# A change to a kernel

A Trainium2 kernel in Tile. Each change is traced through the code before it is run; then its result is given, and at the end why.

## The inputs

The reference program's inputs, by name, type and shape:

~~~text
x: float32 [4, 1024, 256]
ctx_768: float32 [4, 77, 192]
L0_attn_w_attn: float32 [768, 256]
L0_attn_w_proj: float32 [256, 256]
L0_xattn_Wq: float32 [256, 1024]
L0_xattn_Wk: float32 [192, 1024]
L0_xattn_Wv: float32 [192, 1024]
L0_xattn_Wo: float32 [1024, 256]
L0_xattn_bo: float32 [256]
L0_ffn_w_gate: float32 [1024, 256]
L0_ffn_w_up: float32 [1024, 256]
L0_ffn_w_down: float32 [256, 1024]
L1_attn_W: float32 [784, 256]
L1_xattn_Wq: float32 [256, 512]
L1_xattn_Wk: float32 [192, 512]
L1_xattn_Wv: float32 [192, 512]
L1_xattn_Wo: float32 [512, 256]
L1_xattn_bo: float32 [256]
L1_ffn_w_gate: float32 [704, 256]
L1_ffn_w_up: float32 [704, 256]
L1_ffn_w_down: float32 [256, 704]
~~~

## The kernel

This version passes the check below. Parts that the changes do not touch are left out, as marked.

~~~python
import math
from collections import deque
from contextlib import ExitStack
import numpy as np
import ml_dtypes
import concourse.bass as bass
import concourse.tile as tile
from concourse import mybir
from concourse._compat import with_exitstack
F32 = mybir.dt.float32
F32R = mybir.dt.float32r
BF = mybir.dt.bfloat16
I32 = mybir.dt.int32
AF = mybir.ActivationFunctionType
ALU = mybir.AluOpType
AX = mybir.AxisListType
PSUM = bass.MemoryType.PSUM
DRAM = bass.MemoryType.DRAM
B, T, C = 4, 1024, 256
NT = T // 128
H = 16
D = 16
NEG = -30000.0
ABS_ACT = (1, 5)
def const_arrays():
    bf = ml_dtypes.bfloat16
    c = {}
    c["ident"] = np.eye(128, dtype=np.float32)
    c["identb"] = np.eye(128).astype(bf)
    q = np.arange(128)[:, None]
    k = np.arange(128)[None, :]
    c["maskb"] = np.where(k > q, NEG, 0.0).astype(bf)
    c["maskTb"] = np.ascontiguousarray(c["maskb"].T)
    c["tri"] = np.where(q <= k, 1.0, 0.0).astype(np.float32)
    dl = np.zeros((2, 96, T))
    dl[:, 0:3] = 1.0
    t = np.arange(T) % 128
    for r in range(63):
        dl[0, 15 + r] = t == r + 1
        dl[1, 15 + r] = t == r + 65
    dl[0, 78] = t >= 64
    c["dl0"] = dl.astype(bf)
    dr = np.zeros((96, 4, 2, 128))
    ind = np.zeros((96, 4, 32))
    for p in range(3):
        for h in range(4):
            dr[3 + p * 4 + h, h] = -1.0
            ind[3 + p * 4 + h, h] = 1.0
    for r in range(63):
        dr[15 + r] = np.where(np.arange(128) % 64 < r + 1, NEG, 0.0)
    dr[78] = NEG
    c["dr0"] = dr.reshape(96, 1024).astype(bf)
    c["ind"] = ind.reshape(96, 128).astype(bf)
    start = 2.0 ** (-(2.0 ** (-(math.log2(H) - 3))))
    sl = np.array([start * start**i for i in range(H)], dtype=np.float32)
    parts = []
    r = sl.astype(np.float64)
    for _ in range(3):
        p = r.astype(bf)
        parts.append(p)
        r = r - p.astype(np.float64)
    pos = np.arange(T)
    hi = (pos // 8 * 8).astype(np.float64)
    lo = (pos % 8).astype(np.float64)
    rq = np.zeros((H, 12, T), np.float64)
    rk = np.zeros((H, 14, T), np.float64)
    for h in range(H):
        r = 0
        for p in parts:
            s = float(p[h])
            for w in (hi, lo):
                rq[h, r], rk[h, r] = s, w
                rq[h, r + 1], rk[h, r + 1] = w, -s
                r += 2
        rk[h, 12:] = 1.0
    c["alq"] = np.ascontiguousarray(rq.reshape(4, 4, 12, 2, 512).transpose(2, 0, 3, 1, 4)).astype(bf)
    c["alk"] = np.ascontiguousarray(rk.transpose(1, 0, 2)).astype(bf)
    return c
NF0, NP0, NS0 = 10, 8, 30
NS1 = (95, 76, 85)
class Kern:
    MAGIC = 12582912.0
    LAG0, LAG1 = 2, 2
    GQ, NQ = (2, 2, 2, 2), (12, 12, 12, 12)
    NW = ((25, 25, 38, 38),) * 4
    def const(self, *names):
        for nm, dt in names:
            t = self.cp.tile([96 if nm == "ind" else 128, 128], dt, name=nm)
            self.nc.sync.dma_start(t, self.c[nm])
            setattr(self, nm, t)
    XU = (("L0_xattn", 0), ("L0_xattn", 1), ("L1_xattn", 0))
    def __init__(self, ctx, tc, ins, out, consts, nb=B):
        self.tc, self.nc = tc, tc.nc
        nc = self.nc
        self.i, self.c, self.out = ins, consts, out
        self.nb = nb
        self.cp = ctx.enter_context(tc.tile_pool(name="cp", bufs=1))
        self.sb = ctx.enter_context(tc.tile_pool(name="sb", bufs=1))
        self.ps = ctx.enter_context(tc.tile_pool(name="ps", bufs=1, space=PSUM))
        self.dr = ctx.enter_context(tc.tile_pool(name="dr", bufs=1, space=DRAM))
        self.n = 0
        self.const(("ident", F32))
        for nm, w, v in (("mhalf", NT, -0.5), ("ones", 128, 1.0), ("eps1", 1, 1e-7), ("magic", 1, self.MAGIC)):
            t = self.cp.tile([128, w], F32, name=nm)
            nc.gpsimd.memset(t, v)
            setattr(self, nm, t)
        self.X = {}
        self.absn = 0
        self.phase, self.turn = 0, {}
        self.xs = {}
        self.ready = {}
        self.w1 = None
        self.drn = 0
    BUFS = {"X": 4, "V": 4, "QS": 2, "KS": 2, "P": 4, "ot": 2, "q4s": 2, "qr": 2, "VsJ": 4, "wst": 2, "E": 2, "kh": 1, "qp": 2, "g_ew": 2}
    BANKS = (
        {"S": (0, 1), "M": (2, 3), "M0": (0, 1, 2, 3), "Q": (2, 3), "U": (0,), "D": (0, 1), "O": (7,), "T": (4, 5, 6), "W": (4, 5, 6)},
        {"S": (0, 1), "Q": (2, 3), "U": (2, 3), "D": (2, 3), "O": (7,), "T": (4, 5, 6), "W": (4, 5, 6), "TB": (0, 1, 2, 3), "WB": (0, 1, 2, 3)},
    )
    XL = {"xX": "yTh", "R2": "yTl", "M0": "WAh", "M1": "WAl", "U0": "qp", "U1": "qp", "E": "V", "xph": "qr", "xpl": "qr"}
    FL = (
        None,
        {"xn": "ot", "xX": "QS", "E": "V", "xph": "y0", "xpl": "y1", "wst": "P", "kh": "KS", "q4s": "VsJ", "ps": 0},
        {"xn": "DL0", "xX": "QS", "E": "V", "xph": "WAh", "xpl": "WAl", "wst": "P", "kh": "yTh", "q4s": "VsJ", "ps": 1},
        {"xn": "DL1", "xX": "KS", "E": "V", "xph": "qp", "xpl": "qp", "wst": "P", "kh": "yTl", "q4s": "VsJ", "ps": 1},
    )
    @staticmethod
    def lane(alt):
        return ("TB", "WB") if (alt or {}).get("ps") else ("T", "W")
    def t(self, shape, dt, tag, alt=None):
        self.n += 1
        tag = (alt or {}).get(tag, tag)
        if tag[0] == "_":
            return self.sb.tile(shape, dt, tag=tag, name=f"s{tag}_{self.n}", bufs=2)
        return self.sb.tile(shape, dt, tag=tag, name=f"{tag}_{self.n}", bufs=self.BUFS.get(tag, 1))
    def p(self, tag):
        self.n += 1
        banks = self.BANKS[self.phase][tag]
        self.turn[banks] = self.turn.get(banks, -1) + 1
        k = banks[self.turn[banks] % len(banks)]
        return self.ps.tile([128, 512], F32, tag=f"B{k}", name=f"{tag}_{self.n}", bufs=1)
    def load_x(self, b, src):
        v = src.rearrange("(g t p) c -> g p t c", g=2, p=128)
        for g in range(2):
            self.X[b, g] = self.t([128, 4, C], F32, "X")
            self.nc.sync.dma_start(self.X[b, g], v[g])
    def store_x(self, b, dst, g, t0=0, n=4):
        v = dst.rearrange("(g t p) c -> g p t c", g=2, p=128)
        self.nc.sync.dma_start(v[g][:, t0 : t0 + n], self.X[b, g][:, t0 : t0 + n])
    def xt(self, b, i):
        return self.X[b, i // 4][:, i % 4, :]
    def split_sb(self, h, l, src, eng=None):
        nc = self.nc
        nc.scalar.activation(h, src, AF.Copy)
        (eng or nc.vector).tensor_tensor(l, src, h.bitcast(F32), ALU.subtract)
    evac_hl = split_sb
    def mm3(self, out, a, b, first=True, last=True):
        nc = self.nc
        seq = []
        for (ah, al), (bh, bl) in zip(a, b):
            seq += [(ah, bh), (ah, bl), (al, bh)]
        for n, (x, y) in enumerate(seq):
            nc.tensor.matmul(out, x, y, start=first and n == 0, stop=last and n == len(seq) - 1)
    def stats(self, x):
        nc = self.nc
        n = x.shape[1]
        st = self.t([128, 4, 6], F32, "_lnst")[:, :n]
        mv = self.t([128, 4, 2], F32, "_lnmv")[:, :n]
        for i in range(n):
            nc.vector.bn_stats(st[:, i, :], x[:, i, :])
        for i in range(n):
            nc.vector.bn_aggr(mv[:, i, :], st[:, i, :])
        rs = self.t([128, 4], F32, "_lnrs")[:, :n]
        v = self.t([128, 4], F32, "_lnv")[:, :n]
        w = self.t([128, 4], F32, "_lnw")[:, :n]
        nc.gpsimd.tensor_scalar(v, mv[:, :, 1], 1e-5, 0.0, ALU.add, ALU.add)
        nc.gpsimd.tensor_tensor(rs, v, self.mhalf[:, :n], ALU.pow)
        nc.gpsimd.tensor_tensor(w, rs, rs, ALU.mult)
        nc.gpsimd.tensor_tensor(w, w, v, ALU.mult)
        nc.gpsimd.tensor_scalar(w, w, -0.5, 1.5, ALU.mult, ALU.add)
        nc.gpsimd.tensor_tensor(rs, rs, w, ALU.mult)
        nc.gpsimd.tensor_scalar(w, mv[:, :, 0], -1.0, 1.0, ALU.mult, ALU.mult)
        return rs, w
    def ln(self, b, g, src=None, t0=0, n=4, alt=None):
        nc = self.nc
        xn = self.t([128, n if alt else 4, C], F32, "xn", alt)[:, :n]
        if src is None:
            x = self.X[b, g][:, t0 : t0 + n]
        else:
            x = xn
            nc.sync.dma_start(x, src.rearrange("(g t p) c -> g p t c", g=2, p=128)[g])
        rs, mb = self.stats(x)
        for i in range(n):
            nc.gpsimd.tensor_scalar(xn[:, i, :], x[:, i, :], mb[:, i : i + 1], rs[:, i : i + 1], ALU.add, ALU.mult)
        return xn
    def xT(self, xn, h, l, tag="T"):
        n = xn.shape[1]
        for c in range(2):
            ps = self.p(tag)
            for j in range(n):
                self.nc.tensor.transpose(ps[:, j * 128 : (j + 1) * 128], xn[:, j, c * 128 : (c + 1) * 128], self.ident)
            self.evac_hl(h[:, c, :], l[:, c, :], ps[:, : n * 128])
    def prep_w(self, src, n, name, scale_cols=None):
        nc = self.nc
        d = self.dr.tile([2, 128, 2, n], F32, name=name)
# ... lines 205 to 216 left out
    def load_w(self, d, n):
        h = self.t([128, 2, n], F32R, "WAh")
        l = self.t([128, 2, n], F32R, "WAl")
        self.nc.sync.dma_start(h.bitcast(F32), d[0])
        self.nc.sync.dma_start(l.bitcast(F32), d[1])
        return h, l
    def qkv(self, src, wd, nw, gl=None, w=None):
# ... lines 224 to 227 left out
        for c in range(2):
            self.n += 1
            dr.append(self.dr.tile([8, 128, T], BF, tag=f"dr{c}", name=f"dr{c}_{self.n}", bufs=2))
        for half in range(2):
            xn = self.ln(None, half, src, alt={"xn": "X"} if self.phase == 0 else None)
            V.append(self.t([128, 4, H * 17 + 15], F32, "V"))
            vv.append(V[half][:, :, 0 : H * 17].rearrange("p t (h e) -> p t h e", e=17))
            nc.gpsimd.memset(V[half][:, :, H * 17 :], 0.0)
            nc.gpsimd.memset(vv[half][:, :, :, 16:17], 1.0)
            h = self.t([128, 2, 512], F32R, "yTh")
            l = self.t([128, 2, 512], F32R, "yTl")
            self.xT(xn, h, l, "Q")
            yield
            hs = slice(half * 512, (half + 1) * 512)
            for c in range(2):
                pt = self.t([128, 6, 512], BF, "qp")
                for s in range(2):
                    ps = self.p("Q")
                    o = s * 256 + c * 128
                    self.mm3(ps, [(wh[:, k, o : o + 128], wl[:, k, o : o + 128]) for k in range(2)], [(h[:, k, :], l[:, k, :]) for k in range(2)])
                    r = self.t([128, 512], F32, "qr")
                    nc.scalar.activation(pt[:, 5 * s], ps, AF.Copy)
                    nc.vector.tensor_tensor(r, ps, pt[:, 5 * s], ALU.subtract)
                    nc.gpsimd.tensor_scalar(pt[:, 1 + 3 * s], r, 1.0, 1.0, ALU.mult, ALU.mult)
                    nc.gpsimd.tensor_tensor(pt[:, 2 + s], r, pt[:, 1 + 3 * s], ALU.subtract)
                    yield
                d = dr[c]
                nc.sync.dma_start(d[1:7, :, hs].rearrange("t p n -> p t n"), pt)
                nc.sync.dma_start(d[0::7, :, hs].rearrange("t p n -> p t n"), pt[:, 0::5])
            n = 256 if gl is None else 272
            for e in range(4):
                ps = self.p("Q")
                i = half * 4 + e
                tk = slice(e * 128, (e + 1) * 128)
                self.mm3(ps[:, :n], [(h[:, k, tk], l[:, k, tk]) for k in range(2)], [(wh[:, k, 512 : 512 + n], wl[:, k, 512 : 512 + n]) for k in range(2)])
                nc.scalar.activation(vv[half][:, e, :, 0:16], ps[:, :256].rearrange("p (h e) -> p h e", h=H), AF.Copy)
                if gl is not None:
                    nc.scalar.activation(gl[:, i, :], ps[:, 256:272], AF.Copy)
                yield
        return V, dr
    def stacks(self, g, dr, alibi):
        nc = self.nc
        QS = self.t([110, 2, 4, 512], BF, "QS")
        KS = self.t([110, 4, T], BF, "KS")
        c, o = g // 2, (g % 2) * 4
        for st, t0 in ((QS, (1, 0)), (KS, (4, 5))):
            for r in range(2):
                v = dr[c][t0[r] : t0[r] + 3].rearrange("t (d h) n -> (t d) h n", h=8)[:, o : o + 4, :]
                if st is KS:
                    nc.sync.dma_start(KS[r * 48 : r * 48 + 48], v)
                else:
                    for a in range(2):
                        nc.sync.dma_start(QS[r * 48 : r * 48 + 48, a], v[:, :, a * 512 : a * 512 + 512])
        if alibi:
            nc.sync.dma_start(QS[96:108], self.c["alq"][:, g])
            nc.sync.dma_start(KS[96:110], self.c["alk"][:, g * 4 : g * 4 + 4, :])
        return QS, KS
    def prep_a0(self):
        self.wa0 = self.prep_w(self.i["L0_attn_w_attn"], 768, "wa0", 256)
        self.const(("identb", BF), ("maskb", BF), ("maskTb", BF))
    def prep_p0(self):
        self.wp0 = self.prep_w(self.i["L0_attn_w_proj"], 256, "wp0")
        self.const(("tri", F32), ("ind", BF))
        yield
    def a0_max(self, st, mt, tag="M"):
        nc = self.nc
        QS, KS = st
        def unit(pieces, diag, out):
            S = self.p(tag)
            n = len(pieces)
            w = pieces[0][3] - pieces[0][2]
            st_ = 512 // n
            Sv = S.rearrange("p (n k) -> p n k", n=n)
            for x, (hh, i, k0, k1) in enumerate(pieces):
                nc.tensor.matmul(Sv[:, x, 0:w], QS[:108, i // 4, hh, i % 4 * 128 : i % 4 * 128 + 128], KS[:108, hh, k0:k1], start=x == 0, stop=not diag and x == n - 1)
            if diag:
                r = self.maskb if n == 1 else self.maskb.unsqueeze(1).to_broadcast([128, n, 128])
                o = Sv[:, 0, w - 128 : w] if n == 1 else Sv[:, :, w - 128 : w]
                nc.tensor.matmul(o, self.identb, r, start=False, stop=True)
            nc.vector.tensor_reduce(out, Sv[:, :, 0:w], AX.X, ALU.max)
        for part in range(2):
            b0 = part * 4
            yield unit([(hh, b0, part * 512, part * 512 + 128) for hh in range(4)], True, mt[:, :, b0])
            for p in range(2):
                yield unit([(p * 2 + e, b0 + 1, part * 512, part * 512 + 256) for e in range(2)], True, mt[:, p * 2 : p * 2 + 2, b0 + 1])
            for i in (2, 3):
                for hh in range(4):
                    yield unit([(hh, b0 + i, part * 512, part * 512 + (i + 1) * 128)], True, mt[:, hh, b0 + i : b0 + i + 1])
            if part == 0:
                self.a0_put_max(st, mt, 0)
        for i in range(4, 8):
            for hh in range(4):
                yield unit([(hh, i, 0, 512)], False, mt[:, hh, 4 + i : 5 + i])
        nc.vector.tensor_tensor(mt[:, :, 4:8], mt[:, :, 4:8], mt[:, :, 8:12], ALU.max)
        self.a0_put_max(st, mt, 1)
    def a0_put_max(self, st, mt, part):
        nc = self.nc
        ps = self.p("M")
        m8 = self.t([128, 4, 4], F32, "_m8")
        nc.vector.tensor_scalar(m8, mt[:, :, part * 4 : part * 4 + 4], -1.0, None, ALU.mult)
        nc.tensor.transpose(ps[:16, :128], m8.rearrange("p h i -> p (h i)"), self.ident)
        pr = self.t([16, 2, 128], BF, "VsJ")
        nc.scalar.activation(pr[:, 0, :], ps[:16, :128], AF.Copy)
        nc.vector.tensor_tensor(pr[:, 1, :], ps[:16, :128], pr[:, 0, :], ALU.subtract)
        for p in range(2):
            nc.sync.dma_start(st[0][108 + p : 109 + p, part].rearrange("o h (i n) -> o (h i) n", n=128), pr[:, p, :])
    def a0_main(self, st, V, y, g, O, pend):
        nc = self.nc
        units = [(c, j) for c in range(4) for j in range(2 * c + 2)]
        def scores(c, j):
            q0 = max(j, 2 * c) * 128
            w = (2 * c + 2) * 128 - q0
            dg = j >= 2 * c
            P = self.t([128, 4, 256], F32, "P")
            for p in range(2):
                S = self.p("S").rearrange("p (h k) -> p h k", h=2)
                for e in range(2):
                    hh = 2 * p + e
                    nc.tensor.matmul(S[:, e, 0:w], st[1][:110, hh, j * 128 : (j + 1) * 128], st[0][:110, q0 // 512, hh, q0 % 512 : q0 % 512 + w], start=e == 0, stop=not dg and e == 1)
                if dg:
                    nc.tensor.matmul(S[:, :, 0:128], self.identb, self.maskTb.unsqueeze(1).to_broadcast([128, 2, 128]), start=False, stop=True)
                nc.scalar.activation(P[:, 2 * p : 2 * p + 2, 256 - w :], S[:, :, 0:w], AF.Exp)
            return P, 256 - w
        def pv(c, j, P, o0):
            if c % 2 == 0 and j == 0:
                O[0] = self.p("O")
            o = (c % 2) * 256
            for hh in range(4):
                h = g * 4 + hh
                nc.tensor.matmul(O[0][hh * 32 : hh * 32 + 32, o + o0 : o + 256], V[j // 4][:, j % 4, h * 17 : h * 17 + 32], P[:, hh, o0:], start=c % 2 == 0 and j == 0, stop=c % 2 == 1 and j == 2 * c + 1)
            if c % 2 == 1 and j == 2 * c + 1:
                self.o_out(O[0], y, g, c // 2)
        for c, j in units:
            pend.append((pv, (c, j) + scores(c, j)))
            if len(pend) > self.LAG0:
                f, a = pend.popleft()
                f(*a)
            yield
    def o_out(self, O, y, g, ch):
        nc = self.nc
        ot = self.t([128, 512], F32, "ot")
        nc.scalar.activation(ot, O, AF.Copy)
        ps = self.p("U")[:, :512]
        for j in range(4):
            nc.tensor.transpose(ps[:, j * 128 : (j + 1) * 128], ot[:, j * 128 : (j + 1) * 128], self.ident)
        pv = ps.rearrange("p (q h e) -> p q h e", q=4, h=4)
        r = self.t([128, 4, 4], F32, "_orec")
        nc.vector.reciprocal(r, pv[:, :, :, 16])
        nc.vector.tensor_tensor(
            y[ch][:, :, g * 64 : (g + 1) * 64].rearrange("p q (h e) -> p q h e", h=4),
            pv[:, :, :, 0:16],
            r.unsqueeze(3).to_broadcast([128, 4, 4, 16]),
            ALU.mult,
        )
    def proj_res(self, b, y):
        nc = self.nc
        w = self.t([128, 2, 2, 256], F32R, "WAh")
        for t in range(2):
            nc.sync.dma_start(w[:, t].bitcast(F32), self.wp0[t])
        for jj in range(4):
            ps = self.p("Q")[:, :512]
            for c in range(2):
                for j in range(2):
                    nc.tensor.transpose(ps[:, (c * 2 + j) * 128 : (c * 2 + j + 1) * 128], y[jj // 2][:, (jj % 2) * 2 + j, c * 128 : (c + 1) * 128], self.ident)
            h = self.t([128, 2, 256], F32R, "yTh")
            l = self.t([128, 2, 256], F32R, "yTl")
            self.evac_hl(h.rearrange("p c n -> p (c n)"), l.rearrange("p c n -> p (c n)"), ps)
            po = self.p("Q")[:, :512]
            for j in range(2):
                s = slice(j * 128, (j + 1) * 128)
                self.mm3(po[:, j * 256 : (j + 1) * 256], [(h[:, k, s], l[:, k, s]) for k in range(2)], [(w[:, 0, k, :], w[:, 1, k, :]) for k in range(2)])
            xs = self.X[b, jj // 2][:, (jj % 2) * 2 : (jj % 2) * 2 + 2, :].rearrange("p t c -> p (t c)")
            nc.vector.tensor_tensor(xs, xs, po, ALU.add)
            yield
    def A0_front(self, b, w=None):
        V, dr = yield from self.qkv(self.i["x"][b], self.wa0, 768, w=w)
        st = self.stacks(0, dr, True)
        mt = self.t([128, 4, 12], F32, "_mt")
        yield from self.a0_max(st, mt, "M0" if b == 0 else "M")
        self.ready[0, b] = V, dr, st
    def A0(self, b, after):
        V, dr, st = self.ready.pop((0, b))
        y = [self.t([128, 4, C], F32, f"y{k}") for k in range(2)]
        def nxt(g, box):
            box.append(self.stacks(g, dr, True))
            mt = self.t([128, 4, 12], F32, "_mt")
            yield from self.a0_max(box[0], mt)
        O, pend = {}, deque()
        for g in range(4):
            box = []
            side = nxt(g + 1, box) if g < 3 else after
            if g == self.GQ[b]:
                side = weave(side, 28, take(after, self.NQ[b]), self.NQ[b])
            yield from weave(self.a0_main(st, V, y, g, O, pend), 20, side, self.NW[b][g])
            if g < 3:
                st = box[0]
        while pend:
            f, a = pend.popleft()
            f(*a)
        self.load_x(b, self.i["x"][b])
        yield from self.proj_res(b, y)
    def prep_ctx(self):
        nc = self.nc
        self.MD, self.UD = [], []
        for u in range(3):
            self.MD.append(self.dr.tile([128, 4, 2, 2, 4, 154], F32, name=f"MD{u}"))
            self.UD.append(self.dr.tile([616, 2, 4, 256], F32, name=f"UD{u}"))
        self.bo = []
        for L in range(2):
            t = self.cp.tile([128, 256], F32, name=f"bo{L}")
            nc.sync.dma_start(t, self.i[f"L{L}_xattn_bo"].partition_broadcast(128))
            self.bo.append(t)
    def load_ctx(self):
        nc = self.nc
        st = self.t([128, 1024], F32, "wst")[:96, : 2 * 308].rearrange("p (c n) -> p c n", c=2)
        nc.sync.dma_start(st, self.i["ctx_768"].rearrange("(c p) n -> p c n", p=96))
        self.cxh = self.t([96, 2, 308], F32R, "E")
        self.cxl = self.t([96, 2, 308], F32R, "E")
        self.split_sb(self.cxh, self.cxl, st)
    def prep_x(self, u):
        nc = self.nc
        L, half = self.XU[u]
        if u != 1:
            self.load_ctx()
        for h2 in range(4):
            o = half * 512 + h2 * 128
            hl = self.t([96, 2, 2, 2, 2, 2, 64], F32R, "xX")
            for n, nm in enumerate(("Wk", "Wv")):
                st = self.t([128, 1024], F32, "wst")[:96, :256].rearrange("p (c n) -> p c n", c=2)
                nc.sync.dma_start(st, self.i[L + "_" + nm][:, o : o + 128].rearrange("(c p) n -> p c n", p=96))
                sv = st.rearrange("p c (h d) -> p (c h) d", d=64).unsqueeze(2).to_broadcast([96, 4, 2, 64])
                self.split_sb(hl[:, n, 0].rearrange("p c h a d -> p (c h) a d"), hl[:, n, 1].rearrange("p c h a d -> p (c h) a d"), sv, nc.gpsimd)
            for n, nm in enumerate(("_Wq", "_Wo")):
                Wst = self.t([128, 2, 256], F32R, "xph" if n == 0 else "xpl")
                s2 = self.t([128, 1024], F32, "wst")[:, :512].rearrange("p (c n) -> p c n", c=2)
                sv = self.i[L + nm][o : o + 128, :].rearrange("(c p) n -> p c n", p=64)
                nc.sync.dma_start(s2[0:64], sv)
                nc.sync.dma_start(s2[64:128], sv)
                if n == 0:
                    nc.gpsimd.tensor_scalar(s2, s2, 0.125, 1.0, ALU.mult, ALU.mult)
                nc.scalar.activation(Wst, s2, AF.Copy)
                nc.gpsimd.tensor_tensor(Wst[64:128], s2[64:128], Wst[64:128].bitcast(F32), ALU.subtract)
                if n == 0:
                    ms = self.t([128, 2, 2, 4, 2, 77], F32R, "R0")
                for e in range(2):
                    hh = h2 * 2 + e
                    ps = self.p("T")
                    self.mm3(ps[:, :308], [(hl[:, n, 0, c, e].rearrange("p a d -> p (a d)"), hl[:, n, 1, c, e].rearrange("p a d -> p (a d)")) for c in range(2)], [(self.cxh[:, c, :], self.cxl[:, c, :]) for c in range(2)])
                    kk = self.t([128, 2, 308], F32R, "kh")
                    self.evac_hl(kk[:, 0], kk[:, 1], ps[:, :308])
                    if n == 0:
                        for c in range(2):
# ... lines 480 to 483 left out
                    else:
# ... lines 485 to 494 left out
                        for r0, r1 in ((0, 64), (64, 77)):
                            nc.sync.dma_start(ud[hh * 77 + r0 : hh * 77 + r1], uv[r0:r1])
                    yield
                if n == 0:
# ... lines 499 to 501 left out
    def XA(self, b, L, gs=(0, 1), alt=None, keep=None):
        nc = self.nc
        T_, W_ = self.lane(alt)
        n = len(gs) * 512
        h = self.t([128, 2, n], F32R, "xX", alt)
        l = self.t([128, 2, n], F32R, "R2", alt)
        for k, g in enumerate(gs):
            xn = self.ln(b, g, alt=alt)
            self.xT(xn, h[:, :, k * 512 : (k + 1) * 512], l[:, :, k * 512 : (k + 1) * 512], T_)
            x = self.X[b, g]
            nc.gpsimd.tensor_tensor(x, x, self.bo[L].unsqueeze(1).to_broadcast([128, 4, C]), ALU.add)
            yield
        for u in (0, 1) if L == 0 else (2,):
            if keep:
                M, U = keep
            elif alt:
                M = [self.t([128, 2, 616], F32R, f"M{c}", alt) for c in range(2)]
                U = [self.t([128, 5, 256], F32R, f"U{t}", alt) for t in range(2)]
            else:
                M = self.t([128, 2, 2, 616], F32R, "R0")
                M = [M[:, c] for c in range(2)]
                U = self.t([128, 2, 5, 256], F32R, "R1")
                U = [U[:, t] for t in range(2)]
# ... lines 525 to 531 left out
            def head(i):
                k = i - 4 * gs[0]
                tk = slice(k * 128, (k + 1) * 128)
                E = self.t([128, 616 if alt else 704], F32, "E", alt)
                mx = self.t([128, 8], F32, "_xmx")
                sm = self.t([128, 8], F32, "_xsm")
                for g in range(2):
                    S = self.p(T_)[:, :308]
                    hs = slice(g * 308, (g + 1) * 308)
                    self.mm3(S, [(h[:, c, tk], l[:, c, tk]) for c in range(2)], [(M[c][:, 0, hs], M[c][:, 1, hs]) for c in range(2)])
                    Sv = S.rearrange("p (h k) -> p h k", k=77)
                    nc.vector.tensor_reduce(mx[:, g * 4 : g * 4 + 4], Sv, AX.X, ALU.max, negate=True)
                    for k in range(4):
                        n = g * 4 + k
                        nc.scalar.activation(E[:, n * 77 : (n + 1) * 77], Sv[:, k, :], AF.Exp, bias=mx[:, n : n + 1], accum_out=sm[:, n : n + 1])
                nc.vector.reciprocal(sm, sm)
                E8 = E[:, :616].rearrange("p (h k) -> p h k", k=77)
                nc.gpsimd.tensor_tensor(E8, E8, sm.unsqueeze(2).to_broadcast([128, 8, 77]), ALU.mult)
                return E
            def tail(i, E):
# ... lines 552 to 573 left out
    def prep_f0(self):
        nc = self.nc
        self.wgud = self.dr.tile([128, 2, 4, 2, 256], BF, name="wgud")
        self.wdd = self.dr.tile([128, 2, 1024], BF, name="wdd")
        self.mean = []
        for n, nm in enumerate(("w_gate", "w_up", "w_down")):
# ... lines 580 to 582 left out
            for c in range(2):
# ... lines 584 to 587 left out
                else:
                    nc.sync.dma_start(st.rearrange("p (c n) -> p c n", c=4), src[c * 512 : (c + 1) * 512, :].rearrange("(c p) n -> p c n", p=128))
                nc.vector.tensor_reduce(acc[:, c : c + 1], st, AX.X, ALU.add, apply_absolute_value=True)
            ps = self.p("T")
            nc.tensor.matmul(ps[:, 0:2], self.ones, acc, start=True, stop=True)
            mn = self.cp.tile([128, 1], F32, name=f"mean{n}")
            nc.vector.tensor_reduce(mn, ps[:, 0:2], AX.X, ALU.add)
# ... lines 595 to 606 left out
    def F0(self, b):
# ... lines 608 to 613 left out
        for g in range(2):
            xn = self.ln(b, g)
            ac = self.t([128, 4], F32, "_f0ac")
            nc.vector.tensor_reduce(ac, xn, AX.X, ALU.max, apply_absolute_value=True)
            sc = self.t([128, 5, 4], F32, "_f0sc")
            nc.vector.tensor_scalar(ac, ac, 1e-5, None, ALU.max)
# ... lines 620 to 631 left out
            for c in range(2):
                for i in range(4):
                    nc.tensor.transpose(ps[:, (c * 4 + i) * 128 : (c * 4 + i + 1) * 128], xq[:, i, c * 128 : (c + 1) * 128], self.identb)
            nc.scalar.activation(xT, ps, AF.Copy)
            yield
            h2 = self.t([128, 2, 1024], F32, "R2")
            def up(i):
                hp = h2[:, i % 2]
                for n in range(4):
                    S = self.p("T")
# ... lines 642 to 652 left out
                a = self.t([128, 4], F32, "_f0a")
                nc.vector.tensor_reduce(a[:, 0:1], hp, AX.X, ALU.max, apply_absolute_value=True)
                nc.vector.tensor_scalar(a[:, 1:2], a[:, 0:1], sc[:, 4, i : i + 1], 1e-5, ALU.mult, ALU.max)
                nc.vector.reciprocal(a[:, 2:3], a[:, 1:2])
# ... lines 657 to 663 left out
            def down(g, i, a, hq):
                ps = self.p("W").bitcast(BF)
                for c in range(8):
                    nc.tensor.transpose(ps[:, c * 128 : (c + 1) * 128], hq[:, c * 128 : (c + 1) * 128], self.identb)
                hT = self.t([128, 1024], BF, "xpl")
                nc.scalar.activation(hT, ps, AF.Copy)
                po = self.p("W")
                for c in range(8):
                    nc.tensor.matmul(po[:, :256], hT[:, c * 128 : (c + 1) * 128], wd[:, c, :], start=c == 0, stop=c == 7)
                xr = self.X[b, g][:, i, :]
                nc.vector.scalar_tensor_tensor(xr, po[:, :256], a[:, 3:4], xr, ALU.mult, ALU.add)
# ... lines 675 to 687 left out
    def prep_a1(self):
        self.wa1 = self.prep_w(self.i["L1_attn_W"], 784, "wa1")
        yield
    def a1_gates(self, gl):
# ... lines 692 to 701 left out
        lv = lg.rearrange("p t h -> p h t")
        nc.tensor.matmul(ps[:, 0:128].rearrange("p (h t) -> p h t", h=H), self.tri, lv, start=True, stop=True)
        nc.tensor.matmul(ps[:, 128:256].rearrange("p (h t) -> p h t", h=H), self.ones, lv, start=True, stop=True)
        lt = self.t([128, 2, H, NT], F32, "g_lt")
        nc.scalar.activation(lt.rearrange("p a h t -> p (a h t)"), ps[:, 0:256], AF.Copy)
# ... lines 707 to 715 left out
        W = self.dr.tile([4, 3, 32, 128], BF, tag="locd", name=f"locd_{self.n}", bufs=2)
# ... lines 717 to 733 left out
    def eo(d):
        return sum(NT - 1 - k for k in range(d))
    def A1(self, parts):
        nc = self.nc
        DL = [self.t([96, T], BF, f"DL{s}") for s in range(2)]
        for s in range(2):
            nc.sync.dma_start(DL[s], self.c["dl0"][s])
        DU = self.t([128, 1024], F32, "DU")
        ub = DU[:, 512:1024]
        DRs = []
        def add_dr(t):
            nc.sync.dma_start(t[:96].bitcast(BF), self.c["dr0"])
            DRs.append(t[:96].bitcast(BF).rearrange("k (h j t) -> k h j t", h=4, j=2))
        add_dr(DU[:, 0:512])
        DR = {}
        Ds, O, st = {}, {}, {}
        runs = [(b, g, cs) for b, cs in parts for g in range(4)]
        chunks = [(r, b, g, c) for r, (b, g, cs) in enumerate(runs) for c in cs]
        def stack(r):
            b, g, _ = runs[r]
            st[r] = self.stacks(g, self.ready[1, b][1], False)
        def load_gates(r, b, g, c, new):
            W = self.ready[1, b][3]
            if new:
                for s in range(2):
                    nc.sync.dma_start(DL[s][3:15], W[g].rearrange("p (h j) n -> (p h) (j n)", h=4))
            for x in [c] if not new else [c] if len(DRs) == 1 else [c, c + 1]:
                DR[r, x] = DRs[self.drn % len(DRs)]
                self.drn += 1
                nc.sync.dma_start(DR[r, x][0:3].rearrange("k h j t -> k h (j t)"), W[g].rearrange("p (h j) n -> p h (j n)", h=4)[:, :, x * 256 : x * 256 + 256])
        def local(k):
            S = self.p("D")
            nc.tensor.matmul(S, self.ind, DL[0][:, k * 512 : (k + 1) * 512], start=True, stop=True)
            nc.scalar.activation(ub, S, AF.Exp)
        def decay(r, b, g, c):
            Dt = self.t([128, 2, 4, 128], F32, "y1")
            for k in range(2):
                j = 2 * c + k
                pd = self.p("D").rearrange("p (h t) -> p h t", h=4)
                for s in range(2):
                    q = slice(s * 64, s * 64 + 64)
                    nc.tensor.matmul(pd[:, :, q], DL[s][:, j * 128 : (j + 1) * 128], DR[r, c][:, :, k, q], start=s == 0, stop=s == 1)
                nc.scalar.activation(Dt[:, k], pd, AF.Exp)
            Ds[r, c] = Dt
        def scores(r, b, g, c, j):
            V, ew = self.ready[1, b][0], self.ready[1, b][2]
            hs = slice(g * 4, g * 4 + 4)
            q0 = max(j, 2 * c) * 128
            w = (2 * c + 2) * 128 - q0
            P = self.t([128, 4, 256], F32, "P")
            i0 = max(j + 1, 2 * c)
            ni = 2 * c + 2 - i0
            Vs = None
            if ni:
                Vs = self.t([128, 2, 83], F32, "VsJ")
                nc.gpsimd.memset(Vs[:, :ni, 68:83], 0.0)
                d = i0 - j - 1
                o, sd = self.eo(d) + j, NT - 1 - d
                nc.gpsimd.tensor_tensor(
                    Vs[:, :ni, 0:68].rearrange("p i (h e) -> p i h e", h=4),
                    V[j // 4][:, j % 4, g * 68 : g * 68 + 68].rearrange("p (h e) -> p h e", h=4).unsqueeze(1).to_broadcast([128, ni, 4, 17]),
                    ew[:, o : o + (ni - 1) * sd + 1 : sd, hs].unsqueeze(3).to_broadcast([128, ni, 4, 17]),
                    ALU.mult,
                )
            for p in range(2):
                S = self.p("S").rearrange("p (h k) -> p h k", h=2)
                for e in range(2):
                    hh = 2 * p + e
                    nc.tensor.matmul(S[:, e, 0:w], st[r][1][:96, hh, j * 128 : (j + 1) * 128], st[r][0][:96, q0 // 512, hh, q0 % 512 : q0 % 512 + w], start=e == 0, stop=e == 1)
                Pv = P[:, 2 * p : 2 * p + 2, 256 - w :]
                self.absn += 1
                if self.absn % 8 in ABS_ACT:
                    nc.scalar.activation(Pv, S[:, :, 0:w], AF.Abs)
                else:
                    nc.vector.tensor_reduce(Pv, S[:, :, 0:w].unsqueeze(3), AX.X, ALU.max, apply_absolute_value=True)
            Pw = P[:, :, 256 - w :]
            nc.scalar.activation(Pw, Pw, AF.Square, bias=self.eps1)
            if j >= 2 * c:
                Pd = P[:, :, 256 - w : 384 - w]
                nc.gpsimd.tensor_tensor(Pd, Pd, Ds[r, c][:, j - 2 * c], ALU.mult)
            return P, Vs, i0
        def pv(r, b, g, c, j, P, Vs, i0):
            V = self.ready[1, b][0]
            if j == 2 * c:
                O[r, c] = self.p("O")
            Oc = O[r, c]
            fin = (c > 0 and j == 2 * c - 1) or (c == 0 and j == 1)
            for i in range(max(j, 2 * c), 2 * c + 2):
                c0 = (i - 2 * c) * 128
                for hh in range(4):
                    h = g * 4 + hh
                    rows = slice(hh * 32, hh * 32 + 32)
                    if i == j:
                        lhs, o0 = V[j // 4][:, j % 4, h * 17 : h * 17 + 32], 256 + c0
                    else:
                        lhs, o0 = Vs[:, i - i0, hh * 17 : hh * 17 + 32], c0
                    nc.tensor.matmul(Oc[rows, o0 : o0 + 128], lhs, P[:, hh, c0 : c0 + 128], start=j == 2 * c and i == 2 * c, stop=fin and i == 2 * c + 1)
            if fin:
                out(b, g, c, Oc)
        def out(b, g, c, Oc):
# ... lines 834 to 845 left out
            y = self.t([128, 2, 4, 16], F32, "yy")
            nc.vector.tensor_tensor(y, pv_[:, :, :, 0:16], r.unsqueeze(3).to_broadcast([128, 2, 4, 16]), ALU.mult)
            xv = self.X[b, c // 2][:, (c % 2) * 2 : (c % 2) * 2 + 2, g * 64 : (g + 1) * 64]
            nc.gpsimd.tensor_tensor(xv, xv, y.rearrange("p q h e -> p q (h e)"), ALU.add)
        pend = deque()
        need = None
        stack(0)
        load_gates(*chunks[0], True)
        yield
        decay(*chunks[0])
        for n, (r, b, g, c) in enumerate(chunks):
            units = [2 * c, 2 * c + 1] + list(range(2 * c))
            nxt = chunks[n + 1] if n + 1 < len(chunks) else None
            new = nxt and nxt[0] != r
            if n == 0 or chunks[n - 1][1] != b:
                self.load_x(b, self.xs[b] if b in self.xs else self.i["x"][b])
            if n == 0:
                t = self.t([128, 2, 512], F32, "y0")
                for k in range(2):
                    add_dr(t[:, k])
                load_gates(*nxt, False)
            nx2 = chunks[n + 2] if n + 2 < len(chunks) else None
            if nx2 and nx2[0] == r:
                load_gates(*nx2, False)
            if c % 2 == 0:
                need = (r, c // 2)
            for m, j in enumerate(units):
                if r + 1 < len(runs) and r + 1 not in st and (1, runs[r + 1][0]) in self.ready:
                    stack(r + 1)
                pend.append((r, b, g, c, j) + scores(r, b, g, c, j))
                if len(pend) > self.LAG1:
                    pv(*pend.popleft())
                if need and (pend[0][0], pend[0][3] // 2) == need:
                    local(need[1])
                    need = None
                if nxt:
                    if new and m == 1:
                        load_gates(*nxt, True)
                    if m == (len(units) - 1 if new else min(3, len(units) - 1)):
                        decay(*nxt)
                yield
        while pend:
            pv(*pend.popleft())
            yield
    def A1_front(self, b):
        gl = self.t([128, NT, H], F32, "g_lt")
        V, dr = yield from self.qkv(self.xs[b] if b in self.xs else self.i["x"][b], self.wa1, 784, gl)
        self.ready[1, b] = (V, dr) + self.a1_gates(gl)
        yield
    def fp4(self, x, nb, guard, alt=None):
# ... lines 896 to 899 left out
        sc = self.t([128, 2, 44], F32, "q4s", alt)[:p, :, :nb]
        nc.vector.tensor_reduce(sc[:, 0], v, AX.X, ALU.max, apply_absolute_value=True)
        nc.vector.tensor_scalar(sc[:, 0], sc[:, 0], 1.0 / 6.0, guard, ALU.mult, ALU.max)
        nc.vector.tensor_scalar(sc[:, 1], sc[:, 0], -(1.0 + 2.0**-22), None, ALU.mult)
        nc.vector.reciprocal(sc[:, 1], sc[:, 1])
        nc.gpsimd.tensor_tensor(v, v, sc[:, 1].unsqueeze(2).to_broadcast([p, nb, 16]), ALU.mult)
        m = self.t([128, 704], BF, "kh", alt)[:p, :n]
        nc.scalar.activation(m, x, AF.Abs, scale=2.0**22 - 2.0**16)
        nc.vector.scalar_tensor_tensor(x, m, 1.5 * 2.0**22, x, ALU.max, ALU.add)
        nc.vector.scalar_tensor_tensor(x, m, 1.5 * 2.0**22, x, ALU.max, ALU.subtract)
        nc.gpsimd.tensor_tensor(v, v, sc[:, 0].unsqueeze(2).to_broadcast([p, nb, 16]), ALU.mult)
    KD = ((0, 128), (128, 128), (256, 128), (384, 128), (512, 96), (608, 96))
    def prep_f1_up(self):
        nc = self.nc
        self.g1d = self.dr.tile([2, 128, 2, 2, 2, 352], F32, name="g1d")
# ... lines 915 to 931 left out
    def prep_f1_down(self):
        nc = self.nc
        self.d1d = self.dr.tile([128, 2, 6, 256], F32, name="d1d")
# ... lines 935 to 949 left out
    def F1(self, b, groups=((0, 4), (4, 4)), alt=None, keep=None):
        nc = self.nc
        T_, W_ = self.lane(alt)
# ... lines 953 to 962 left out
        for t0, nt in groups:
# ... lines 964 to 972 left out
            def up(i):
                tk = slice(i * 128, (i + 1) * 128)
                hp = self.t([128, 704], F32, "E", alt)
                for q in range(2):
                    tu = self.t([128, 1024], F32, "wst", alt)
                    th, uu = tu[:, 0:352], tu[:, 512:864]
                    for n in range(2):
                        S = self.p(T_)[:, :352]
# ... lines 981 to 991 left out
            def down(g, t0, nt, i, hp):
                hh = self.t([128, 768], F32R, "xph", alt)
                hl2 = self.t([128, 768], F32R, "xpl", alt)
                pt = self.p(W_)
                for c in range(4):
                    nc.tensor.transpose(pt[:, c * 128 : (c + 1) * 128], hp[:, c * 128 : (c + 1) * 128], self.ident)
                self.evac_hl(hh[:, :512], hl2[:, :512], pt)
                po = self.p(W_)
                for c in range(2):
                    nc.tensor.transpose(po[:96, 256 + c * 128 : 384 + c * 128], hp[:, 512 + c * 96 : 608 + c * 96], self.ident)
                self.evac_hl(hh[:96, 512:], hl2[:96, 512:], po[:96, 256:])
                cs = [(slice(0, n), slice(c * 128, (c + 1) * 128)) for c, (_, n) in enumerate(self.KD)]
                self.mm3(po[:, :256], [(hh[c], hl2[c]) for c in cs], [(d1[0][cs[c][0], c, :], d1[1][cs[c][0], c, :]) for c in range(6)])
                xr = self.X[b, g][:, t0 % 4 + i, :]
                nc.vector.scalar_tensor_tensor(xr, po[:, :256], 0.5, xr, ALU.mult, ALU.add)
# ... lines 1007 to 1021 left out
def zip2(*gens):
    gens = list(gens)
    while gens:
        for g in list(gens):
            try:
                next(g)
            except StopIteration:
                gens.remove(g)
        yield
def run_all(g):
    for _ in g:
        pass
def chain(*gens):
    for g in gens:
        yield from g
def take(g, n):
    for _ in range(n):
        if next(g, g) is g:
            return
        yield
def weave(a, na, b, nb):
    live = {0: (a, na), 1: (b, nb)}
    done = [0, 0]
    while live:
        k = min(live, key=lambda k: done[k] / live[k][1])
        try:
            next(live[k][0])
            done[k] += 1
        except StopIteration:
            del live[k]
        yield
def spill(K, b):
    K.n += 1
    K.xs[b] = K.dr.tile([T, C], F32, name=f"xs{b}")
    for g in range(2):
        K.store_x(b, K.xs[b], g)
    yield
def XF(K, b):
    yield from K.XA(b, 1, (0,), K.XL)
    f1 = K.F1(b, keep=K.w1)
    yield from zip2(late(lambda: K.XA(b, 1, (1,), K.XL, K.mu)), take(f1, 20))
    yield from f1
def late(f):
    yield from f()
def schedule(K, nb):
# ... lines 1067 to 1082 left out
    for b in range(nb):
        side = chain(K.XA(nb - 1, 0), K.F0(nb - 1), spill(K, nb - 1)) if b == 0 else XF(K, b - 1)
        if b + 1 < nb:
            main = chain(take(a1, 44), weave(take(a1, 22), 22, K.A1_front(b + 1), 19), take(a1, 14))
            run_all(take(main, K.LAG1 + 1))
            run_all(weave(main, 96, side, 85 if b == 0 else 68))
        else:
            run_all(take(a1, K.LAG1 + 1))
            xf = XF(K, b - 1)
            run_all(weave(take(a1, 21), 21, take(xf, 20), 20))
            run_all(take(a1, K.LAG1 + 1))
            run_all(weave(a1, 55, zip2(xf, K.XA(b, 1, (0,), K.XL)), 62))
    b = nb - 1
    def lanes(ks):
        return zip2(*(K.F1(b, ((2 * k, 2),), K.FL[k], K.w1) for k in ks))
    run_all(weave(chain(K.XA(b, 1, (1,), {**K.XL, "ps": 1}), lanes((2, 3))), 2, lanes((0, 1)), 1))
def parts(K, phases, nb):
# ... lines 1100 to 1109 left out
    elif ph == "A1":
        K.const(("identb", BF), ("maskTb", BF), ("tri", F32), ("ind", BF))
        run_all(K.prep_a1())
        K.phase = 1
# ... lines 1114 to 1116 left out
    if ph == "F0":
        K.const(("identb", BF))
    if ph == "A0":
        run_all(K.A0_front(0))
# ... lines 1121 to 1138 left out
def decoder_kernel(ctx, tc, ins, consts, out, phases=None, nb=B):
    K = Kern(ctx, tc, ins, out, consts, nb=nb)
    if phases is None or len(phases) == 6:
        schedule(K, nb)
    else:
        parts(K, phases, nb)
_TRANS = ("L0_ffn_w_gate", "L0_ffn_w_up", "L0_ffn_w_down", "L0_attn_w_attn", "L0_xattn_Wq", "L1_xattn_Wq", "L0_attn_w_proj", "L1_attn_W")
_INS = ["x", "ctx_768", "L0_attn_w_attn", "L0_attn_w_proj", "L0_xattn_Wq", "L0_xattn_Wk", "L0_xattn_Wv", "L0_xattn_Wo", "L0_xattn_bo", "L0_ffn_w_gate", "L0_ffn_w_up", "L0_ffn_w_down", "L1_attn_W", "L1_xattn_Wq", "L1_xattn_Wk", "L1_xattn_Wv", "L1_xattn_Wo", "L1_xattn_bo", "L1_ffn_w_gate", "L1_ffn_w_up", "L1_ffn_w_down"]
# ... lines 1147 to 1159 left out
def build(nc, arrays, phases=None, nb=B):
    consts = const_arrays()
    ins = {k: nc.dram_tensor(f"in_{k}", v.shape, mybir.dt.from_np(v.dtype), kind="ExternalInput").ap() for k, v in arrays.items()}
    cs = {k: nc.dram_tensor(f"c_{k}", v.shape, mybir.dt.from_np(v.dtype), kind="ExternalInput").ap() for k, v in consts.items()}
    out = nc.dram_tensor("out", (nb, T, C), F32, kind="ExternalOutput").ap()
    with tile.TileContext(nc, schedule_with_timeline_sim=True) as tc:
        decoder_kernel(tc, ins, cs, out, phases=phases, nb=nb)
    feed = {f"in_{k}": v for k, v in arrays.items()}
    feed.update({f"c_{k}": v for k, v in consts.items()})
    return feed
def kernel(**inputs):
    import concourse.bacc as _bacc
    from concourse.bass_utils import run_bass_kernel_spmd as _run
    nc = _bacc.Bacc("TRN2", target_bir_lowering=False, num_devices=1, dynamic_dma_scratch_size=1024)
    feed = build(nc, prepare(inputs))
    r = _run(nc, [feed], core_ids=[0])
    return r.results[0]["out"]
~~~

## The check

Each version is built for the chip and then run in the instruction-level simulator with its race detector on. The run must end, and the outputs must be finite and agree with the reference within bounds. A version can fail by a data race, a semaphore race, a deadlock, NaN or inf, wrong values, a read of memory that it has not written, or a refusal by the build. The simulator fills memory that was never written with NaN and refuses most reads of bytes that still belong to an earlier tile. Tile gives a tile its slot at its first write; tiles of one tag take their slots in the order in which the code first writes them, while other ready work may be reordered; a deadlock over slots is found when the kernel is built. The race detector takes semaphore waits and drains, with what follows from them, as order. Queue order serves between TensorE's matmuls and transposes, except in the row-tile case below; on another engine it does not order a compute instruction's write after an earlier compute instruction's read, whatever the distance. It also counts as data races, when nothing orders them, two engines on one PSUM bank and 32-partition quadrant, reads included; two matmuls from different row tiles of one tiling mode into one bank and quadrant; and two Pool instructions in which different Q7 cores both read or both write the same 16 partitions, the cores being counted from each operand's start partition. A wait on an engine's compute instruction covers its earlier compute instructions. Most reads of SBUF or PSUM bytes last written under another tensor's name are refused, padding included.

## Change 1, to the kernel above

~~~diff
--- before.py
+++ after.py
@@ -80,7 +80,7 @@
 NS1 = (95, 76, 85)
 class Kern:
     MAGIC = 12582912.0
-    LAG0, LAG1 = 2, 2
+    LAG0, LAG1, PAIR = 1, 2, 2
     GQ, NQ = (2, 2, 2, 2), (12, 12, 12, 12)
     NW = ((25, 25, 38, 38),) * 4
     def const(self, *names):
@@ -343,9 +343,9 @@
                 S = self.p("S").rearrange("p (h k) -> p h k", h=2)
                 for e in range(2):
                     hh = 2 * p + e
-                    nc.tensor.matmul(S[:, e, 0:w], st[1][:110, hh, j * 128 : (j + 1) * 128], st[0][:110, q0 // 512, hh, q0 % 512 : q0 % 512 + w], start=e == 0, stop=not dg and e == 1)
+                    self.lead = nc.tensor.matmul(S[:, e, 0:w], st[1][:110, hh, j * 128 : (j + 1) * 128], st[0][:110, q0 // 512, hh, q0 % 512 : q0 % 512 + w], start=e == 0, stop=not dg and e == 1)
                 if dg:
-                    nc.tensor.matmul(S[:, :, 0:128], self.identb, self.maskTb.unsqueeze(1).to_broadcast([128, 2, 128]), start=False, stop=True)
+                    self.lead = nc.tensor.matmul(S[:, :, 0:128], self.identb, self.maskTb.unsqueeze(1).to_broadcast([128, 2, 128]), start=False, stop=True)
                 nc.scalar.activation(P[:, 2 * p : 2 * p + 2, 256 - w :], S[:, :, 0:w], AF.Exp)
             return P, 256 - w
         def pv(c, j, P, o0):
@@ -359,9 +359,11 @@
                 self.o_out(O[0], y, g, c // 2)
         for c, j in units:
             pend.append((pv, (c, j) + scores(c, j)))
-            if len(pend) > self.LAG0:
-                f, a = pend.popleft()
-                f(*a)
+            if len(pend) >= self.LAG0 + self.PAIR:
+                with self.tc.issue_after(self.lead.ins):
+                    for _ in range(self.PAIR):
+                        f, a = pend.popleft()
+                        f(*a)
             yield
     def o_out(self, O, y, g, ch):
         nc = self.nc
~~~

### Trace

1. The hunks, in order.
 - Hunk 1: `LAG0, LAG1, PAIR = 1, 2, 2`. LAG0 goes from 2 to 1, LAG1 stays 2 and PAIR is new.
 - Hunk 2: in `scores` of `a0_main`, the score matmul and the mask matmul now also store their return value in `self.lead`. Operands, flags and banks (tag `S`, B0 and B1) are unchanged.
 - Hunk 3: the pop changes from one unit when `len(pend) > 2` to two units when `len(pend) >= 3`, inside `with self.tc.issue_after(self.lead.ins):`. This touches the trace position of `pv` and `o_out`: tag `P` (4 slots), O in B7, U in B0, `ot` (2 slots) and `y`.

2. Pop count by hand. Unit 1 appends, length 1. Unit 2, length 2. Unit 3, length 3: two pops (units 1 and 2), length 1. Unit 4, length 2. Unit 5, length 3: units 3 and 4 pop. In general odd units pop and leave 1, and even units leave 2. `units` has 2+4+6+8 = 20 entries per group and there are four groups, with `pend` shared across them. The second group begins at unit 21 with two waiting (19 and 20). Unit 21 pops 19 and 20, whose `pv` is the closure of the earlier group with its own `g`. Unit 80 leaves two, which `while pend:` in `A0` drains. Every unit is popped exactly once and first in, first out. The pop never meets an empty deque, because it needs a length of 3 and takes 2.

3. Does the P ring still fit? `"P": 4`, one tile per unit, first written by the Exp activation. When `scores` of unit n is traced, at most units n-1 and n-2 still wait, so unit n is the third live tile. The tile whose slot unit n takes is that of unit n-4, and its `pv` readers are already traced, since only n-1 and n-2 can be pending. The maximum is three, as with the old rule (append to 3, then pop 1). The ring has a slot to spare.

4. Which instruction is `self.lead` when the block opens? `pend.append((pv, (c, j) + scores(c, j)))` and the `with` run in one `next()` with no `yield` between them. A woven side generator therefore cannot change it, and in the printed code only `scores` of `a0_main` sets it. For j = 0, c = 1: q0 = 256, w = 256, dg false, so lead is the e = 1 matmul of p = 1. For j = 2, c = 1: dg true, so lead is the mask matmul of p = 1. It is always the last TensorE instruction of unit n's scores and is set before its first use.

5. Can the new edge close a cycle? The block records an edge to lead from each TensorE instruction traced inside: 4 `pv` matmuls per popped unit and, on a closing unit, four transposes of `o_out`. All are traced after lead. For lead to depend on one of them, lead's bank or operands would have to be freed by it.
 Lead writes an `S` tile in B1 (the key `(0, 1)` advances twice per unit, so p = 0 and p = 1 take opposite banks whatever the start). It reads QS and KS, or `identb` and `maskTb`; `pv` writes none of these. The B0 or B1 tile before it is an earlier unit's S tile, released by an earlier Exp, a U tile from an earlier `o_out`, released by an earlier reciprocal and multiply, or an M0 or D tile, released by its own earlier readers. All were traced earlier, so the edge points backward in the trace.

6. Slot waits along that edge. Suppose a pair closes an O tile: the first popped unit is (1, 3) and the second is (2, 0). The first ends in `o_out`: the ot copy reads B7, the U tile takes B0, then transposes and VectorE reads follow. The second then does `O[0] = self.p("O")`, whose first matmul waits for the ot copy. U in B0 waits for the latest S tile in B0, that of the current unit, whose reader is its Exp. That Exp needs a P slot, and step 3 shows one freed by an older `pv`. Nothing there waits for the pair being emitted.
 The other pairing, (0, 1) with (1, 0), stays inside one O tile and closes nothing. `ot` has two slots and each `o_out` finishes its transposes before the next one begins in the code.

7. Is the shared O dictionary safe with two pops in a row? `o_out(O[0], ...)` runs inside the closing unit's `pv`, and `O[0]` is replaced only by a later `pv` with even c and j = 0. FIFO order keeps old and new separate, also at a group switch: unit (3, 7) of group g closes before (0, 0) of g+1 opens. The flags are untouched: start at c even, j = 0 clears each 32-partition quadrant of B7 once, and the odd-c columns 256 to 511 find clear bits and overwrite. The Trainium skill states that rule for matmuls without first_mm. The order among `pv` matmuls is the same as before, so sums are the same.

8. PSUM conflicts and tiles. `pv` has K = 128 and 32-column outputs, one column tile per `hh`; the scores use K = 110 rows from partition 0 and the transposes use 128. None takes a separate row tile at a nonzero start. The skill's TensorE page gives matmul writes in issue order. B7 is read only by the ot copy, a tracked reader of the tile. A NoSync edge withdraws no wait: `pv` still reads P through the tracked Exp write, and the later Exp into the same slot still follows the tile's release. Lead and the block's instructions share no bank: lead is in one of B0/B1 by parity, O is in B7. If parity put lead into B0 with U, TensorE queue order would serve between the two writes, and U's first write would in any case wait for the S tile's release. So the missing semaphore on that edge uncovers nothing.

9. Side work. The yield count of `a0_main` stays 20 per group, so the weave ratios with `nxt` and `after` are as before. Tiles shared with the side: V (4 slots, two per batch) is rewritten for batch b+2 only during `A0(b+1)`, after the drain in `A0(b)`. QS and KS are read by `scores` and the side's max, not by `pv`. `y` is read in `proj_res` after the drain.

10. Names and other users. `self.tc` is set in `__init__`; `PAIR` is a class attribute. `.ins` is taken from the matmul's returned object to give `issue_after` the instruction it wants. `LAG1` is unchanged, so `A1` and `take(..., K.LAG1 + 1)` are too. Part of `schedule` and `parts` is left out; no printed line outside `a0_main` reads `LAG0`.

11. Weighing. No fault was found. The riskiest access is the pair's second `pv` opening B7 while the first's `o_out` still copies it, closed by the O tile's release after `nc.scalar.activation(ot, O, AF.Copy)`. The edge to lead always targets an instruction traced earlier, and P peaks at three of four slots. The forecast is that the version passes; the remaining doubt lies in how the scheduler treats the added edges.

Verdict before the run: it passes the check (chance of passing: 88 in 100).

### Result

The version passed the check. It also gave the right result on a Trainium2 chip.

## Why change 1 passed

A near version produced NaN or inf:

~~~text
NonfiniteError: dt.float32@S_150_734_set:[[512, 128], [1, 512]]_acted has 17 nonfinite elements, 0.02593994140625%
~~~

From that version to this one:

~~~diff
--- before.py
+++ after.py
@@ -81,5 +81,5 @@
 class Kern:
     MAGIC = 12582912.0
-    LAG0, LAG1 = 2, 2
+    LAG0, LAG1, PAIR = 1, 2, 2
     GQ, NQ = (2, 2, 2, 2), (12, 12, 12, 12)
     NW = ((25, 25, 38, 38),) * 4
@@ -344,9 +344,8 @@
                 for e in range(2):
                     hh = 2 * p + e
-                    nc.tensor.matmul(S[:, e, 0:w], st[1][:110, hh, j * 128 : (j + 1) * 128], st[0][:110, q0 // 512, hh, q0 % 512 : q0 % 512 + w], start=e == 0, stop=e == 1)
+                    self.lead = nc.tensor.matmul(S[:, e, 0:w], st[1][:110, hh, j * 128 : (j + 1) * 128], st[0][:110, q0 // 512, hh, q0 % 512 : q0 % 512 + w], start=e == 0, stop=not dg and e == 1)
+                if dg:
+                    self.lead = nc.tensor.matmul(S[:, :, 0:128], self.identb, self.maskTb.unsqueeze(1).to_broadcast([128, 2, 128]), start=False, stop=True)
                 nc.scalar.activation(P[:, 2 * p : 2 * p + 2, 256 - w :], S[:, :, 0:w], AF.Exp)
-            if dg:
-                Pd = P[:, :, 256 - w : 384 - w]
-                nc.gpsimd.affine_select(Pd, Pd, [[0, 4], [1, 128]], ALU.is_ge, 0.0, base=0, channel_multiplier=-1)
             return P, 256 - w
         def pv(c, j, P, o0):
@@ -361,7 +360,9 @@
         for c, j in units:
             pend.append((pv, (c, j) + scores(c, j)))
-            if len(pend) > self.LAG0:
-                f, a = pend.popleft()
-                f(*a)
+            if len(pend) >= self.LAG0 + self.PAIR:
+                with self.tc.issue_after(self.lead.ins):
+                    for _ in range(self.PAIR):
+                        f, a = pend.popleft()
+                        f(*a)
             yield
     def o_out(self, O, y, g, ch):
~~~

The easiest place to break is the diagonal Exp. `a0_max` adds `maskb` before its maximum, so the maximum carried in QS rows 108 and 109 covers only keys up to the query. Yet the ALiBi rows add slope × (key − query), positive for future keys. Head 0's slope is 2^-0.5, about 0.707, so at distance 127 the bias alone is about 89.8, above the roughly 88.7 where fp32 exp overflows.

In this version `self.lead = nc.tensor.matmul(S[:, :, 0:128], self.identb, self.maskTb...` adds -30000 in PSUM before `AF.Exp`, so those entries become 0. The near version stopped the group at `stop=e == 1`, ran Exp on unmasked scores, and zeroed P afterwards with `affine_select`. The message names an S tile, "acted", with 17 nonfinite elements; 17 of 512 × 128 is 0.02594%. Likely these are head 0's far corner, where the content scores shift the exact distances. The code and message decide this: the checker looks at the activation's output, so later zeroing comes too late.

The pairing itself holds because units 1 to 20 pop as (1,2), (3,4) and so on, and each edge points back to `self.lead`, traced earlier.

The trace in hindsight. The forecast was right. Steps 3 and 5 decided it: at most three P tiles live of four, and edges only to earlier instructions. Step 6 is false: "the first popped unit is (1, 3) and the second is (2, 0)". (1, 3) is unit 6 and (2, 0) unit 7, and pairs are (5,6), (7,8), so (1, 2) pops with (1, 3). Also false there: "(0, 1) with (1, 0)"; these are units 2 and 3, in different pairs. Step 11's "pair's second `pv` opening B7" repeats it; an opening `pv` is always first in its pair. Step 9 on V rested on the left-out `schedule`. The mask before Exp was noted as unchanged, not tested. The pass settles the scheduler doubt.

To carry over. When a causal mask is moved from before an Exp to after it, compute the largest unmasked exponent, positional bias included, against a maximum taken only over masked scores.
